# A change to a kernel

A Trainium2 kernel in Tile. Each change is traced through the code before it is run; then its result is given, and at the end why.

## The inputs

The reference program's inputs, by name, type and shape:

~~~text
L0_attn_x: float32 [1, 1024, 512]
L0_attn_Wq: float32 [4096, 512]
L0_attn_Wk: float32 [1024, 512]
L0_attn_Wv: float32 [1024, 512]
L0_attn_Wo: float32 [512, 4096]
L0_attn_q_norm_w: float32 [128]
L0_attn_k_norm_w: float32 [128]
L0_ffn_gate_w: int32 [512, 1792]
L0_ffn_gate_z: int32 [4, 1792]
L0_ffn_gate_s: float32 [4, 1792]
L0_ffn_up_w: int32 [512, 1792]
L0_ffn_up_z: int32 [4, 1792]
L0_ffn_up_s: float32 [4, 1792]
L0_ffn_down_w: int32 [1792, 512]
L0_ffn_down_z: int32 [14, 512]
L0_ffn_down_s: float32 [14, 512]
~~~

## The kernel

This version passes the check below. Lines that stand in the diff are not repeated here, as marked.

~~~python
import math
from contextlib import ExitStack
import numpy as np
import concourse.bass as bass
import concourse.tile as tile
from concourse import mybir
from concourse.masks import make_identity
from concourse._compat import with_exitstack
F32 = mybir.dt.float32
F32R = mybir.dt.float32r
F16 = mybir.dt.float16
BF16 = mybir.dt.bfloat16
I32 = mybir.dt.int32
AF = mybir.ActivationFunctionType
ALU = mybir.AluOpType
AX = mybir.AxisListType
PSUM = bass.MemoryType.PSUM
DRAM = bass.MemoryType.DRAM
P = 128
S = 1024
DM = 512
H = 32
HKV = 8
NH = 4
HD = 128
FF = 1792
NI = FF // P
NT = S // P
KT = DM // P
QB = 256
NQT = QB // P
MAGIC = 0x5F3759DF
Q_SCALE = 2.0**11
P_SCALE = 2.0**14
V_SCALE = 2.0**14
AV_LAG = 8
# ... lines 37 to 42 stand in the diff
def attention_gated_by_ffn_kernel(ctx, tc, x, gu_w, gu_z, gu_s, dn_w, dn_z, dn_s, wq, wkv, wo, qnw, knw, out):
    nc = tc.nc
    ve, se, ge, te, sp = nc.vector, nc.scalar, nc.gpsimd, nc.tensor, nc.sync
    const = ctx.enter_context(tc.tile_pool(name="const", bufs=1))
    dram = ctx.enter_context(tc.tile_pool(name="scratch", bufs=1, space=DRAM))
    psum = ctx.enter_context(tc.tile_pool(name="psum", bufs=2, space=PSUM))
    def ps2(name):
        return psum.tile([P, 2, 512], F32, tag="s", name=name)
    def ps1(tag, name):
        return psum.tile([P, 512], F32, tag=tag, name=name)
    def rsqrt_seed(v, y):
        ve.tensor_scalar(y.bitcast(I32), v.bitcast(I32), 1, None, ALU.logical_shift_right)
        ve.tensor_scalar(y.bitcast(I32), y.bitcast(I32), -1, MAGIC, ALU.mult, ALU.add)
    def rsqrt_steps(pool, v, y, name):
        t = pool.tile([P, v.shape[1]], F32, name=f"{name}_t")
        rsqrt_seed(v, y)
        yield
        for _ in range(3):
            ve.scalar_tensor_tensor(t, v, -0.5, y, ALU.mult, ALU.mult)
            ve.tensor_tensor(t, t, y, ALU.mult)
            yield
            ve.scalar_tensor_tensor(y, t, 1.5, y, ALU.add, ALU.mult)
            yield
    def split_r(src, hi, lo):
        se.copy(hi, src)
        ve.tensor_tensor(lo, src, hi.bitcast(F32), ALU.subtract)
    def mm3(ps, lhs, rhs, first, last):
        (lh, ll), (rh, rl) = lhs, rhs
        te.matmul(ps, lhsT=lh, rhs=rh, start=first, stop=False)
        te.matmul(ps, lhsT=lh, rhs=rl, start=False, stop=False)
        te.matmul(ps, lhsT=ll, rhs=rh, start=False, stop=last)
    ident = const.tile([P, P], F32, name="ident")
    make_identity(nc, ident)
    ones_bf = const.tile([P, P], BF16, name="ones_bf")
    ve.memset(ones_bf, 1.0)
    ones11 = const.tile([1, 1], F32, name="ones11")
    ve.memset(ones11, 1.0)
    rv = const.tile([P, HKV], F32, name="rv")
    wn = const.tile([P, HD], F32, name="wn")
    cs = const.tile([P, 1], F32, name="cs")
    rc = const.tile([P, 1], F32, name="rc")
    kd = [dram.tile([NT, P, 2 * HD], F16, name=f"kd{g}") for g in range(HKV)]
# ... lines 85 to 94 stand in the diff
    xtl = xp.tile([P, KT, S], F32R, name="xtl")
    wp = left.enter_context(tc.tile_pool(name="w", bufs=1))
    ffn = ExitStack()
    fp = ffn.enter_context(tc.tile_pool(name="ffn", bufs=1, side="right"))
    h = fp.tile([P, NI, S], F32, name="h")
    gp = ffn.enter_context(tc.tile_pool(name="gu", bufs=2, side="right"))
    gu_raw, gu_hl = {}, {}
    def gu_load(it):
        wi = gp.tile([P, KT, 256], I32, tag="wi", name=f"gui{it}")
# ... lines 104 to 125 stand in the diff
        cols = slice(tb * 512, tb * 512 + 512)
        for m in range(2):
            ws = slice(m * P, m * P + P)
            for j in range(KT):
                mm3(ps[:, m, :], (wh[:, j, ws], wl[:, j, ws]), (xth[:, j, cols], xtl[:, j, cols]), j == 0, j == KT - 1)
        return ps
    def gu_act(it, tb, ps):
        sg = gp.tile([P, 512], F32, tag="sg", name=f"sg{it}_{tb}")
        se.activation(sg, ps[:, 0, :], AF.Silu)
        ve.tensor_tensor(h[:, it, tb * 512 : tb * 512 + 512], sg, ps[:, 1, :], ALU.mult)
    mv = [const.tile([P, 2, 2], F32, name=f"mv{i}") for i in range(NT // 2)]
    rstd, xs, xn, xt_ps = {}, {}, {}, {}
    def ln_load(t):
        if t < NT // 2:
            xs[t] = gp.tile([P, DM], F32, tag="dsi" if t % 2 else "dzi", name=f"xs{t}")
        else:
            k = t - NT // 2
            xs[t] = h[:, NI - 2 + k // 2, (k % 2) * DM : (k % 2 + 1) * DM]
        sp.dma_start(xs[t], x[t * P : (t + 1) * P, :])
    def ln_stats(t):
        st = const.tile([P, 6], F32, tag="st", name=f"st{t}", bufs=2)
        ve.bn_stats(st, xs[t])
        ve.bn_aggr(mv[t // 2][:, t % 2, :], st)
    def ln_rstd(i):
        var = const.tile([P, 2], F32, tag="var", name=f"var{i}", bufs=2)
        ve.tensor_scalar(var, mv[i][:, :, 1], 1e-5, None, ALU.add)
        y = const.tile([P, 2], F32, name=f"rstd{i}")
        rstd[i] = y
        yield
        yield from rsqrt_steps(const, var, y, f"ln{i}")
    def ln_norm(t):
        xn[t] = gp.tile([P, DM], F32, tag="hl" if t % 2 else "hh", name=f"xn{t}")
        i = t // 2
        ve.tensor_scalar(xn[t], xs[t], mv[i][:, t % 2, 0:1], rstd[i][:, t % 2 : t % 2 + 1], ALU.subtract, ALU.mult)
    def ln_transpose(t):
        xt_ps[t] = ps1("o" if t % 2 else "m", f"xt_ps{t}").rearrange("p (j c) -> p j c", j=KT)
        src = xn[t].rearrange("p (c j) -> p j c", j=KT)
        for j in range(KT):
            te.transpose(xt_ps[t][:, j, :], src[:, j, :], ident)
# ... lines 165 to 171 stand in the diff
            if k in (1, 4):
                ln_stats(2 * a + 2 + (k == 4))
# ... lines 174 to 179 stand in the diff
        ln_load(t)
    gu_load(0)
# ... lines 182 to 195 stand in the diff
    gu_split(1)
    for t in range(4, NT):
        ln_split(t)
    gu_act(0, 0, ps)
    gu_act(1, 0, gu_products(1, 0))
    gu_load(2)
    gu_dequant(2)
# ... lines 203 to 216 stand in the diff
        tb, it = dn_steps[k]
        if it % 2 == 0:
            wi = gp.tile([P, 2, DM], I32, tag="wi", name=f"dni{k}")
            sp.dma_start(wi, dn_w[it * P : (it + 2) * P, :].rearrange("(t p) c -> p t c", p=P))
            wf = gp.tile([P, 2, DM], F32, tag="wf", name=f"dnf{k}")
            wh = gp.tile([P, 2, DM], F32R, tag="wh", name=f"dnh{k}")
            wl = gp.tile([P, 2, DM], F32R, tag="wl", name=f"dnl{k}")
            dn_raw["pair"] = (wi, wf, wh, wl)
        zi = gp.tile([P, DM], I32, tag="dzi", name=f"dnz{k}")
        si = gp.tile([P, DM], F32, tag="dsi", name=f"dns{k}")
        sp.dma_start(zi, dn_z[it].partition_broadcast(P))
        sp.dma_start(si, dn_s[it].partition_broadcast(P))
        dn_raw[k] = tuple(w[:, it % 2, :] for w in dn_raw["pair"]) + (zi, si)
    def dn_dequant(k):
        wi, wf, wh, wl, zi, si = dn_raw[k]
        ve.tensor_tensor(wf, wi, zi, ALU.subtract)
        ge.tensor_tensor(wf, wf, si, ALU.mult)
    def dn_split(k):
        tb, it = dn_steps[k]
        wi, wf, wh, wl, zi, si = dn_raw.pop(k)
        hh = gp.tile([P, 512], F32R, tag="hh", name=f"hh{k}")
        hl = gp.tile([P, 512], F32R, tag="hl", name=f"hl{k}")
# ... lines 239 to 330 stand in the diff
                mm3(ps, (xth[:, j, rows], xtl[:, j, rows]), (self.wh[:, j, :], self.wl[:, j, :]), j == 0, j == KT - 1)
            se.copy(self.f[half][:, r], ps[:, : n * HD].rearrange("p (g d) -> p g d", g=n))
# ... lines 333 to 339 stand in the diff
                for i in range(2):
                    sp.dma_start(vd[2 * self.i + i][:, t, :], v16[:, i].rearrange("p a d -> p (a d)"))
        def inverse(self, half):
            m = HT * self.n
            a = fq.tile([P, m], F32, tag="ms", name=f"ms_{self.name}_{half}")
            y = fq.tile([P, m], F32, tag="inv", name=f"inv_{self.name}_{half}")
            w = fq.tile([P, m], F32, tag="nwt", name=f"nwt_{self.name}_{half}")
            ve.tensor_scalar(a, self.ss[half].rearrange("p t g -> p (t g)"), 1.0 / HD, 1e-6, ALU.mult, ALU.add)
            rsqrt_seed(a, y)
            for step in range(3):
                c = Q_SCALE if step == 2 and self.kind == "q" else 1.0
                ge.tensor_tensor(w, a, y, ALU.mult)
                ge.tensor_tensor(w, w, y, ALU.mult)
                ge.tensor_scalar(w, w, -0.5 * c, 1.5 * c, ALU.mult, ALU.add)
                ge.tensor_tensor(y, y, w, ALU.mult)
            self.inv[half] = y
        def normalize(self, t):
            half, r, n = t // HT, t % HT, self.n
            f = self.f[half][:, r]
            ib = self.inv[half][:, n * r : n * r + n].unsqueeze(2).to_broadcast([P, n, HD])
            ge.tensor_tensor(f, f, ib, ALU.mult)
        def halves(self, t):
            f = self.f[t // HT][:, t % HT]
            n = self.n
            if self.kind == "q":
                a16 = fq.tile([P, 2, n, HD], F16, tag="a16", name=f"q16_{self.i}_{t}", bufs=3)
                hi, lo = a16[:, 0], a16[:, 1]
            else:
                a16 = fq.tile([P, 2, 2, HD], F16, tag="a16", name=f"k16_{self.i}_{t}", bufs=3)
                hi, lo = a16[:, :, 0, :], a16[:, :, 1, :]
                ve.tensor_tensor(f, f, wn.unsqueeze(1).to_broadcast([P, 2, HD]), ALU.mult)
            ve.tensor_copy(hi, f)
            ve.tensor_tensor(lo, f, hi, ALU.subtract)
            tr = fq.tile([P, 2 * n, P], F16, tag="tr", name=f"tr_{self.name}_{t}", bufs=3)
            sp.dma_start_transpose(tr, a16.rearrange("p a g d -> p (a g d)"))
            if self.kind == "q":
                sp.dma_start(qd[self.i][t], tr.rearrange("p c t -> p (c t)"))
# ... lines 377 to 398 stand in the diff
            finishing.pop(0)()
    def queue_half(p, half):
        ts = range(half * HT, half * HT + HT)
        def first(t):
            p.inverse(half)
            p.normalize(t)
        def middle(t):
            p.normalize(t)
            p.halves(t - 1)
        finishing.append(lambda: first(ts[0]))
# ... lines 409 to 429 stand in the diff
    def load_group(g):
        kT[g] = ap1.tile([P, NT, 2, P], F16, tag="kT", name=f"kT{g}")
        sp.dma_start(kT[g].rearrange("p t a k -> p t (a k)"), kd[g].rearrange("t p c -> p t c"))
        vT[g] = ap1.tile([P, NT, 2, HD], F16, tag="vT", name=f"vT{g}")
        sp.dma_start(vT[g].rearrange("p t a d -> p t (a d)"), vd[g])
    def load_queries(g, qb):
        qT[g, qb] = ap1.tile([P, NQT, 2, NH, P], F16, tag="qT", name=f"qT{g}_{qb}")
        sp.dma_start(
# ... lines 438 to 448 stand in the diff
    def relative(u):
        g, qb, hh = units[u]
        w = QB * (qb + 1)
        trel[u] = ap1.tile([P, S], F32, tag="trel", name=f"trel{u}")
        ge.tensor_scalar(trel[u][:, S - w :], nrel[:, S - w :], rc, float(SLOPES[g * NH + hh]), ALU.mult, ALU.mult)
    s_ps, pf, rows16, p16, av_ps, op_ps, later = {}, {}, {}, {}, {}, {}, []
    def scores(u, qt):
        g, qb, hh = units[u]
        w = (NQT * qb + qt + 1) * P
        ps = ps2(f"s{u}_{qt}").rearrange("p a c -> p (a c)")
        q = qT[g, qb][:, qt]
        for c0 in range(0, w, 512):
            c1 = min(w, c0 + 512)
            kt = kT[g][:, c0 // P : c1 // P]
            mm3(ps[:, c0:c1], (q[:, 0, hh, :], q[:, 1, hh, :]), (kt[:, :, 0, :], kt[:, :, 1, :]), True, True)
        s_ps[u, qt] = ps[:, :w]
    def exponentials(u, qt):
        ps = s_ps.pop((u, qt))
        w = ps.shape[1]
# ... lines 468 to 474 stand in the diff
        pf[u, qt] = p.rearrange("p (t k) -> p t k", k=P)
    def split_hi(u, qt):
        least, total, inverse, scale = rows16[u]
        if qt == 0:
# ... lines 479 to 491 stand in the diff
        )
    def values(u, part):
        g, qb, hh = units[u]
        nk = NQT * (qb + 1)
        if part == 0:
            av_ps[u] = ps1("o", f"av{u}")[:, :QB]
        ps = av_ps[u]
        per = nk // NQT
        for kt in range(part * per, part * per + per):
            c0 = max(0, kt - NQT * qb) * P
            mm3(
                ps[:, c0:],
                (vT[g][:, kt, 0, :], vT[g][:, kt, 1, :]),
                (pT[u][:, kt, 0, c0:], pT[u][:, kt, 1, c0:]),
                kt == 0,
# ... lines 507 to 514 stand in the diff
    def heads_lo(u):
# ... lines 516 to 563 stand in the diff
        if done is not None:
            heads_hi(done)
        for stage, lag in ((exponentials, 1), (split_hi, NQT + 1), (split_lo, NQT + 2)):
            if at(n - lag):
                stage(*at(n - lag))
# ... lines 569 to 589 stand in the diff
    a = {n: np.asarray(v) for n, v in inputs.items()}
    gu = np.stack([a["L0_ffn_gate_w"].reshape(P, KT, NI, P), a["L0_ffn_up_w"].reshape(P, KT, NI, P)], axis=3)
    wq = a["L0_attn_Wq"].T.reshape(P, KT, HKV, NH * HD)
    wk = a["L0_attn_Wk"].T.reshape(P, KT, HKV // 2, 2 * HD)
    wv = a["L0_attn_Wv"].T.reshape(P, KT, HKV // 2, 2 * HD)
    def pairs(n):
        return np.stack([a[f"L0_ffn_gate_{n}"].reshape(KT, NI, P), a[f"L0_ffn_up_{n}"].reshape(KT, NI, P)], axis=2).reshape(KT, NI, 2 * P)
    laid = {
        "x": a["L0_attn_x"].reshape(S, DM),
        "gu_w": gu.transpose(2, 0, 1, 3, 4).reshape(NI, P, KT, 2 * P),
        "gu_z": pairs("z"),
        "gu_s": pairs("s"),
        "dn_w": a["L0_ffn_down_w"],
        "dn_z": a["L0_ffn_down_z"],
        "dn_s": a["L0_ffn_down_s"],
        "wq": wq.transpose(2, 0, 1, 3),
        "wkv": np.concatenate([wk, wv], axis=3).transpose(2, 0, 1, 3),
        "wo": a["L0_attn_Wo"].T,
        "qnw": a["L0_attn_q_norm_w"],
        "knw": a["L0_attn_k_norm_w"],
    }
    nc = bacc.Bacc("TRN2", target_bir_lowering=False, num_devices=1)
    arrays, args = {}, []
    for name, v in laid.items():
        v = np.ascontiguousarray(v)
        arrays[f"in_{name}"] = v
        args.append(nc.dram_tensor(f"in_{name}", v.shape, mybir.dt.from_np(v.dtype), kind="ExternalInput").ap())
    args.append(nc.dram_tensor("out_y", (S, DM), F32, kind="ExternalOutput").ap())
    ET = mybir.EngineType
    with tile.TileContext(nc) as tc, tc.manual_schedule(engines={ET.PE, ET.DVE, ET.Activation, ET.Pool}):
        attention_gated_by_ffn_kernel(tc, *args)
    r = run_bass_kernel_spmd(nc, [arrays], core_ids=[0])
    return np.asarray(r.results[0]["out_y"]).reshape(1, S, DM)
~~~

## The check

Each version is built for the chip and then run in the instruction-level simulator with its race detector on. The run must end, and the outputs must be finite and agree with the reference within bounds. A version can fail by a data race, a semaphore race, a deadlock, NaN or inf, wrong values, a read of memory that it has not written, or a refusal by the build. The simulator fills memory that was never written with NaN and refuses most reads of bytes that still belong to an earlier tile. Tile gives a tile its slot at its first write; tiles of one tag take their slots in the order in which the code first writes them, while other ready work may be reordered; a deadlock over slots is found when the kernel is built.

## Change 1, to the kernel above

~~~diff
--- before.py
+++ after.py
@@ -37,6 +37,7 @@
 PF_BUFS = 5
 P16_BUFS = 4
 PT_BUFS = 4
+EARLY = 4
 _START = 2 ** (-(2 ** (-(math.log2(H) - 3))))
 SLOPES = np.array([_START * _START**i for i in range(H)], dtype=np.float32)
 @with_exitstack
@@ -85,10 +86,6 @@
     vd = [dram.tile([P, NT, 2 * HD], F16, name=f"vd{g}") for g in range(HKV)]
     qd = [dram.tile([NT, P, 2 * NH * HD], F16, name=f"qd{g}") for g in range(HKV)]
     gd = dram.tile([NT, P, DM], F32, name="gd")
-    ap1 = ctx.enter_context(tc.tile_pool(name="attn1", bufs=2))
-    nrel = ap1.tile([P, S], F32, name="nrel", bufs=1)
-    ge.iota(nrel, pattern=[[-1, S]], base=S - P, channel_multiplier=1, allow_small_or_imprecise_dtypes=True)
-    ge.affine_select(nrel, nrel, pattern=[[-1, S]], compare_op=ALU.is_ge, fill=1e20, base=S - P, channel_multiplier=1)
     left = ExitStack()
     xp = left.enter_context(tc.tile_pool(name="xnT", bufs=1))
     xth = xp.tile([P, KT, S], F32R, name="xth")
@@ -104,22 +101,27 @@
         sp.dma_start(wi, gu_w[it])
         zi = gp.tile([P, 256], I32, tag="zi", name=f"guz{it}")
         si = gp.tile([P, 256], F32, tag="si", name=f"gus{it}")
-        for gr in range(KT):
-            rows = slice(gr * 32, gr * 32 + 32)
-            sp.dma_start(zi[rows, :], gu_z[gr, it].partition_broadcast(32))
-            sp.dma_start(si[rows, :], gu_s[gr, it].partition_broadcast(32))
+        sp.dma_start(zi, gu_z[:, it].unsqueeze(1).to_broadcast([KT, P // KT, 256]))
+        sp.dma_start(si, gu_s[:, it].unsqueeze(1).to_broadcast([KT, P // KT, 256]))
         gu_raw[it] = (wi, zi, si)
-    def gu_dequant(it):
-        wi, zi, si = gu_raw.pop(it)
-        wf = gp.tile([P, KT, 256], F32, tag="wf", name=f"guf{it}")
-        ve.tensor_tensor(wf, wi, zi.unsqueeze(1).to_broadcast([P, KT, 256]), ALU.subtract)
-        ge.tensor_tensor(wf, wf, si.unsqueeze(1).to_broadcast([P, KT, 256]), ALU.mult)
-        gu_raw[it] = wf
-    def gu_split(it):
-        wh = gp.tile([P, KT, 256], F32R, tag="wh", name=f"guh{it}")
-        wl = gp.tile([P, KT, 256], F32R, tag="wl", name=f"gul{it}")
-        split_r(gu_raw.pop(it), wh, wl)
-        gu_hl[it] = (wh, wl)
+    def gu_dequant(it, half=None):
+        wi, zi, si = gu_raw[it][:3]
+        if len(gu_raw[it]) == 3:
+            wf = gp.tile([P, KT, 256], F32, tag="wf", name=f"guf{it}")
+            gu_raw[it] += (wf,)
+        wf = gu_raw[it][3]
+        c = slice(0, 256) if half is None else slice(half * P, half * P + P)
+        shape = list(wf[:, :, c].shape)
+        ve.tensor_tensor(wf[:, :, c], wi[:, :, c], zi[:, c].unsqueeze(1).to_broadcast(shape), ALU.subtract)
+        ge.tensor_tensor(wf[:, :, c], wf[:, :, c], si[:, c].unsqueeze(1).to_broadcast(shape), ALU.mult)
+    def gu_split(it, half=None):
+        if it not in gu_hl:
+            wh = gp.tile([P, KT, 256], F32R, tag="wh", name=f"guh{it}")
+            wl = gp.tile([P, KT, 256], F32R, tag="wl", name=f"gul{it}")
+            gu_hl[it] = (wh, wl)
+        c = slice(0, 256) if half is None else slice(half * P, half * P + P)
+        wh, wl = gu_hl[it]
+        split_r(gu_raw[it][3][:, :, c], wh[:, :, c], wl[:, :, c])
     def gu_products(it, tb):
         wh, wl = gu_hl[it]
         ps = ps2(f"gu_ps{it}_{tb}")
@@ -165,7 +167,7 @@
     def ln_split(t):
         cols = slice(t * P, (t + 1) * P)
         split_r(xt_ps[t], xth[:, :, cols], xtl[:, :, cols])
-    def ln_pairs(a):
+    def ln_pairs(a, extra=None):
         for t in (2 * a, 2 * a + 1):
             ln_stats(t)
         for k, _ in enumerate(ln_rstd(a)):
@@ -174,6 +176,8 @@
         for k, _ in enumerate(ln_rstd(a + 1)):
             if k in (1, 4):
                 ln_norm(2 * a + (k == 4))
+            if k == 6 and extra:
+                extra()
         for t in (2 * a + 2, 2 * a + 3):
             ln_norm(t)
     for t in range(4):
@@ -182,14 +186,15 @@
     for t in range(4, NT):
         ln_load(t)
     gu_load(1)
-    ln_pairs(0)
-    gu_dequant(0)
+    ln_pairs(0, lambda: gu_dequant(0, 0))
+    gu_dequant(0, 1)
     for t in range(4):
         ln_transpose(t)
         ln_split(t)
-    gu_split(0)
+    gu_split(0, 0)
+    gu_split(0, 1)
+    gu_dequant(1)
     ln_pairs(2)
-    gu_dequant(1)
     ps = gu_products(0, 0)
     for t in range(4, NT):
         ln_transpose(t)
@@ -203,14 +208,6 @@
     gu_act(0, 1, gu_products(0, 1))
     gu_split(2)
     gu_act(1, 1, gu_products(1, 1))
-    for it in range(2, NI):
-        if it + 1 < NI:
-            gu_load(it + 1)
-            gu_dequant(it + 1)
-        gu_act(it, 0, gu_products(it, 0))
-        if it + 1 < NI:
-            gu_split(it + 1)
-        gu_act(it, 1, gu_products(it, 1))
     dn_raw, dn_hl = {}, {}
     dn_steps = [(tb, it) for tb in range(2) for it in range(NI)]
     def dn_load(k):
@@ -239,92 +236,78 @@
         split_r(h[:, it, tb * 512 : tb * 512 + 512], hh, hl)
         split_r(wf, wh, wl)
         dn_hl[k] = (hh, hl, wh, wl)
-    projections = []
-    for k in range(2):
-        dn_load(k)
-        dn_dequant(k)
-    dn_split(0)
-    nd = len(dn_steps)
-    for k, (tb, it) in enumerate(dn_steps):
-        if it == 0:
-            if tb:
-                pair = [ps2(f"dn_ps{tb}_{i}") for i in range(2)]
-                acc = [pair[i // 2][:, i % 2, :] for i in range(4)]
-            else:
-                acc = [ps1("o" if i % 2 else "m", f"dn_ps{tb}_{i}") for i in range(4)]
-        if k + 2 < nd:
-            dn_load(k + 2)
-            dn_dequant(k + 2)
-        if k + 1 < nd:
-            dn_split(k + 1)
-        hh, hl, wh, wl = dn_hl.pop(k)
-        for i in range(4):
-            c = slice(i * P, i * P + P)
-            mm3(acc[i], (hh[:, c], hl[:, c]), (wh, wl), it == 0, it == NI - 1)
-        if it == NI - 1:
-            for i in range(4):
-                go = gp.tile([P, DM], F32, tag="sg", name=f"go{tb}_{i}")
-                se.activation(go, acc[i], AF.Silu)
-                sp.dma_start(gd[tb * 4 + i], go)
-    ffn.close()
-    fq = ctx.enter_context(tc.tile_pool(name="finish", bufs=2, side="right"))
-    qp = left.enter_context(tc.tile_pool(name="qkv", bufs=1))
+    for it in range(2, NI):
+        if it + 1 < NI:
+            gu_load(it + 1)
+            gu_dequant(it + 1)
+        else:
+            for k in range(2):
+                dn_load(k)
+                dn_dequant(k)
+        gu_act(it, 0, gu_products(it, 0))
+        if it + 1 < NI:
+            gu_split(it + 1)
+        else:
+            dn_split(0)
+        gu_act(it, 1, gu_products(it, 1))
     HT = NT // 2
-    qwb = qp.tile([P, HD], F32, name="qwb")
-    kwb = qp.tile([P, HD], F32, name="kwb")
-    sp.dma_start(qwb, qnw.partition_broadcast(P))
-    sp.dma_start(kwb, knw.partition_broadcast(P))
-    wm = qp.tile([P, 1], F32, name="wm")
-    ve.tensor_tensor(wn, qwb, kwb, ALU.mult)
-    ve.tensor_reduce(wm, wn, AX.X, ALU.max, apply_absolute_value=True)
-    ve.tensor_scalar(wm, wm, 1e-5, None, ALU.max)
-    ve.tensor_scalar(cs, wm, 1.0 / (Q_SCALE * Q_SCALE * math.sqrt(HD)), None, ALU.mult)
-    ve.reciprocal(rc, cs)
-    ve.reciprocal(wm, wm)
-    ve.tensor_scalar(wn, wn, wm, -Q_SCALE, ALU.mult, ALU.mult)
+    qwb = wp.tile([P, HD], F32, name="qwb")
+    kwb = wp.tile([P, HD], F32, name="kwb")
+    wm = wp.tile([P, 1], F32, name="wm")
+    def norm_weights():
+        sp.dma_start(qwb, qnw.partition_broadcast(P))
+        sp.dma_start(kwb, knw.partition_broadcast(P))
+        ve.tensor_tensor(wn, qwb, kwb, ALU.mult)
+        ve.tensor_reduce(wm, wn, AX.X, ALU.max, apply_absolute_value=True)
+        ve.tensor_scalar(wm, wm, 1e-5, None, ALU.max)
+        ve.tensor_scalar(cs, wm, 1.0 / (Q_SCALE * Q_SCALE * math.sqrt(HD)), None, ALU.mult)
+        ve.reciprocal(rc, cs)
+        ve.reciprocal(wm, wm)
+        ve.tensor_scalar(wn, wn, wm, -Q_SCALE, ALU.mult, ALU.mult)
+    def spare(k, name):
+        return ps2(name)[:, 0, :] if k else ps1("m", name)
     class Projection:
         def __init__(self, k, kind, i):
             self.k, self.kind, self.i, self.name = k, kind, i, f"{kind}{i}"
             self.n = NH if kind == "q" else 2
-            self.pool = qp if k % 2 else wp
             self.f, self.ss, self.inv = {}, {}, {}
         def load(self):
-            self.raw = self.pool.tile([P, KT, 512], F32, tag="raw", name=f"w{self.name}")
+            self.raw = wp.tile([P, KT, 512], F32, tag="raw", name=f"w{self.name}", bufs=2)
             sp.dma_start(self.raw, (wq if self.kind == "q" else wkv)[self.i])
         def squares(self):
             if self.kind == "kv":
-                self.sq = qp.tile([P, KT, 256], BF16, tag="sq", name=f"sq{self.i}")
+                self.sq = wp.tile([P, KT, 256], BF16, tag="sq", name=f"sq{self.i}")
                 se.activation(self.sq, self.raw[:, :, 256:512], AF.Square)
         def norms(self):
             if self.kind == "kv":
-                pn = ps2(f"n2_ps{self.i}")[:, 0, :256]
+                pn = spare(self.k, f"n2_ps{self.i}")[:, :256]
                 for j in range(KT):
                     te.matmul(pn, lhsT=ones_bf, rhs=self.sq[:, j, :], start=j == 0, stop=j == KT - 1)
-                self.al = qp.tile([P, 256], F32, tag="al", name=f"al{self.i}")
+                self.al = wp.tile([P, 256], F32, tag="al", name=f"al{self.i}")
                 ve.tensor_scalar(self.al, pn, DM / V_SCALE**2, 1e-30, ALU.mult, ALU.max)
                 rsqrt_seed(self.al, self.al)
         def scale(self):
             if self.kind == "kv":
-                pr = ps2(f"al_ps{self.i}")[:, 0, 0:2]
+                pr = spare(self.k, f"al_ps{self.i}")[:, 0:2]
                 for i in range(2):
                     te.matmul(pr[:, i : i + 1], lhsT=self.al[0:1, i * HD : (i + 1) * HD], rhs=ones11, start=True, stop=True)
-                ri = qp.tile([P, 2], F32, tag="ri", name=f"ri{self.i}")
+                ri = wp.tile([P, 2], F32, tag="ri", name=f"ri{self.i}")
                 ve.reciprocal(ri, pr)
                 ve.tensor_scalar(rv[:, 2 * self.i : 2 * self.i + 2], ri, 1.0 / P_SCALE, None, ALU.mult)
                 wv = self.raw[:, :, 256:512]
                 ve.tensor_tensor(wv, wv, self.al.unsqueeze(1).to_broadcast([P, KT, 256]), ALU.mult)
         def split(self, j):
             if j == 0:
-                self.wh = self.pool.tile([P, KT, 512], F32R, tag="wh", name=f"wh_{self.name}")
-                self.wl = self.pool.tile([P, KT, 512], F32R, tag="wl", name=f"wl_{self.name}")
+                self.wh = wp.tile([P, KT, 512], F32R, tag="wh", name=f"wh_{self.name}", bufs=2)
+                self.wl = wp.tile([P, KT, 512], F32R, tag="wl", name=f"wl_{self.name}", bufs=2)
             se.copy(self.wh[:, j], self.raw[:, j])
-            ge.tensor_tensor(self.wl[:, j], self.raw[:, j], self.wh[:, j].bitcast(F32), ALU.subtract)
+            ve.tensor_tensor(self.wl[:, j], self.raw[:, j], self.wh[:, j].bitcast(F32), ALU.subtract)
         def tile(self, t):
             n, half, r = self.n, t // HT, t % HT
             if r == 0:
                 self.f[half] = fq.tile([P, HT, n, HD], F32, tag="f", name=f"f_{self.name}_{half}", bufs=3)
                 self.ss[half] = fq.tile([P, HT, n], F32, tag="ss", name=f"ss_{self.name}_{half}", bufs=3)
-                self.jk = qp.tile([P, NH, HD], BF16, tag="jk", name=f"jk_{self.name}_{half}")
+                self.jk = wp.tile([P, NH, HD], BF16, tag="jk", name=f"jk_{self.name}_{half}")
             ps = ps1("o" if t % 2 else "m", f"ps_{self.name}_{t}")
             rows = slice(t * P, (t + 1) * P)
             for j in range(KT):
@@ -333,7 +316,7 @@
             for i in range(n):
                 se.activation(self.jk[:, i], ps[:, i * HD : (i + 1) * HD], AF.Square, accum_out=self.ss[half][:, r, i : i + 1])
             if self.kind == "kv":
-                v16 = qp.tile([P, 2, 2, HD], F16, tag="v16", name=f"v16_{self.i}_{t}", bufs=3)
+                v16 = wp.tile([P, 2, 2, HD], F16, tag="v16", name=f"v16_{self.i}_{t}", bufs=3)
                 vp = ps[:, 256:512].rearrange("p (g d) -> p g d", g=2)
                 se.copy(v16[:, :, 0, :], vp)
                 ve.tensor_tensor(v16[:, :, 1, :], vp, v16[:, :, 0, :], ALU.subtract)
@@ -377,22 +360,55 @@
             else:
                 for i in range(2):
                     sp.dma_start(kd[2 * self.i + i][t], tr[:, 2 * i : 2 * i + 2].rearrange("p c t -> p (c t)"))
+    projections = []
     for pr in range(HKV // 2):
         for kind, i in (("kv", pr), ("q", 2 * pr), ("q", 2 * pr + 1)):
             projections.append(Projection(len(projections), kind, i))
-    def prepare(p, t):
-        if t == 0:
-            p.load()
-        elif t == 1:
-            p.squares()
-        elif t == 2:
-            p.norms()
-        elif t == 3:
-            p.scale()
-        else:
-            p.split(t - 4)
-    for t in range(NT):
-        prepare(projections[0], t)
+    def prepare(k, t):
+        if k < len(projections):
+            p = projections[k]
+            if t == 0:
+                p.squares()
+            elif t == 1:
+                p.norms()
+            elif t == 2:
+                p.scale()
+            elif t < 7:
+                p.split(t - 3)
+    nd = len(dn_steps)
+    for k, (tb, it) in enumerate(dn_steps):
+        if it == 0:
+            if tb:
+                pair = [ps2(f"dn_ps{tb}_{i}") for i in range(2)]
+                acc = [pair[i // 2][:, i % 2, :] for i in range(4)]
+            else:
+                acc = [ps1("o" if i % 2 else "m", f"dn_ps{tb}_{i}") for i in range(4)]
+        if k + 2 < nd:
+            dn_load(k + 2)
+            dn_dequant(k + 2)
+        if k + 1 < nd:
+            dn_split(k + 1)
+        hh, hl, wh, wl = dn_hl.pop(k)
+        for i in range(4):
+            c = slice(i * P, i * P + P)
+            mm3(acc[i], (hh[:, c], hl[:, c]), (wh, wl), it == 0, it == NI - 1)
+        if k == 4:
+            projections[0].load()
+            projections[1].load()
+            norm_weights()
+        if k >= nd - 8:
+            prepare(0, k - nd + 8)
+        if it == NI - 1:
+            for i in range(4):
+                go = gp.tile([P, DM], F32, tag="sg", name=f"go{tb}_{i}")
+                se.activation(go, acc[i], AF.Silu)
+                sp.dma_start(gd[tb * 4 + i], go)
+    ffn.close()
+    fq = ctx.enter_context(tc.tile_pool(name="finish", bufs=2, side="right"))
+    ap1 = ctx.enter_context(tc.tile_pool(name="attn1", bufs=2, side="right"))
+    nrel = ap1.tile([P, S], F32, name="nrel", bufs=1)
+    ge.iota(nrel, pattern=[[-1, S]], base=S - P, channel_multiplier=1, allow_small_or_imprecise_dtypes=True)
+    ge.affine_select(nrel, nrel, pattern=[[-1, S]], compare_op=ALU.is_ge, fill=1e20, base=S - P, channel_multiplier=1)
     finishing = []
     def finish_step():
         if finishing:
@@ -409,21 +425,8 @@
         for t in ts[1:]:
             finishing.append(lambda t=t: middle(t))
         finishing.append(lambda: p.halves(ts[-1]))
-    for k, p in enumerate(projections):
-        for t in range(NT):
-            if k + 1 < len(projections):
-                prepare(projections[k + 1], t)
-            p.tile(t)
-            finish_step()
-            if len(finishing) > HT:
-                finish_step()
-            if t % HT == HT - 1:
-                queue_half(p, t // HT)
-    left.close()
-    ap2 = ctx.enter_context(tc.tile_pool(name="attn2", bufs=2))
-    y = ap2.tile([P, NT, DM], F32, name="y", bufs=1)
     NB = S // QB
-    units = [(g, qb, hh) for g in range(HKV) for qb in range(NB) for hh in range(NH)]
+    units = [(g, qb, hh) for g in range(HKV) for qb in reversed(range(NB)) for hh in range(NH)]
     kT, vT, qT, woh, wol = {}, {}, {}, {}, {}
     trel, pT, oT, wor = {}, {}, {}, {}
     state = {}
@@ -438,11 +441,11 @@
             qT[g, qb].rearrange("p t a g q -> p t (a g q)"), qd[g][qb * NQT : (qb + 1) * NQT].rearrange("t p c -> p t c")
         )
     def load_wo(g, i):
-        wor[g, i] = ap2.tile([P, DM], F32, tag="wor", name=f"wor{g}_{i}", bufs=2)
+        wor[g, i] = late[0].tile([P, DM], F32, tag="wor", name=f"wor{g}_{i}", bufs=2)
         sp.dma_start(wor[g, i], wo[(g * NH + i) * HD : (g * NH + i + 1) * HD, :])
     def split_wo(g, i):
-        woh[g, i] = ap2.tile([P, DM], F32R, tag="woh", name=f"woh{g}_{i}", bufs=5)
-        wol[g, i] = ap2.tile([P, DM], F32R, tag="wol", name=f"wol{g}_{i}", bufs=5)
+        woh[g, i] = late[0].tile([P, DM], F32R, tag="woh", name=f"woh{g}_{i}", bufs=5)
+        wol[g, i] = late[0].tile([P, DM], F32R, tag="wol", name=f"wol{g}_{i}", bufs=5)
         raw = wor.pop((g, i))
         se.copy(woh[g, i], raw)
         ge.tensor_tensor(wol[g, i], raw, woh[g, i].bitcast(F32), ALU.subtract)
@@ -468,7 +471,7 @@
         if qt == 0:
             rows16[u] = [ap1.tile([P, NQT], F32, tag=f"row{k}", name=f"row{k}_{u}", bufs=4) for k in range(4)]
         least, total, inverse, scale = rows16[u]
-        p = ap2.tile([P, S], F32, tag="pf", name=f"pf{u}_{qt}", bufs=PF_BUFS)[:, :w]
+        p = ap1.tile([P, S], F32, tag="pf", name=f"pf{u}_{qt}", bufs=PF_BUFS)[:, :w]
         c = slice(qt, qt + 1)
         ve.tensor_tensor_reduce(p, ps, trel[u][:, S - w :], cs, 3e38, ALU.add, ALU.min, least[:, c])
         se.activation(p, p, AF.Exp, bias=least[:, c], scale=-1.0, accum_out=total[:, c])
@@ -479,13 +482,13 @@
             ve.reciprocal(inverse, total)
             ve.tensor_scalar(scale, inverse, P_SCALE, None, ALU.mult)
         nk = pf[u, qt].shape[1]
-        p16[u, qt] = ap2.tile([P, NT, 2, P], F16, tag="p16", name=f"p16_{u}_{qt}", bufs=P16_BUFS)[:, :nk]
+        p16[u, qt] = ap1.tile([P, NT, 2, P], F16, tag="p16", name=f"p16_{u}_{qt}", bufs=P16_BUFS)[:, :nk]
         se.activation(p16[u, qt][:, :, 0, :], pf[u, qt], AF.Copy, scale=scale[:, qt : qt + 1])
     def split_lo(u, qt):
         p, h16 = pf.pop((u, qt)), p16.pop((u, qt))
         nk = p.shape[1]
         if qt == 0:
-            pT[u] = ap2.tile([P, NT, 2, QB], F16, tag="pT", name=f"pT{u}", bufs=PT_BUFS)
+            pT[u] = late[0].tile([P, NT, 2, QB], F16, tag="pT", name=f"pT{u}", bufs=PT_BUFS)
         ve.scalar_tensor_tensor(h16[:, :, 1, :], p, rows16[u][3][:, qt : qt + 1], h16[:, :, 0, :], ALU.mult, ALU.subtract)
         sp.dma_start_transpose(
             pT[u][:, :nk, :, qt * P : qt * P + P].rearrange("p t a q -> p (t a) q"), h16.rearrange("p t a k -> p (t a k)")
@@ -507,8 +510,8 @@
                 kt == nk - 1,
             )
     def heads_hi(u):
-        oh = ap2.tile([P, QB], F32R, tag="oh", name=f"oh{u}", bufs=9)
-        ol = ap2.tile([P, QB], F32R, tag="ol", name=f"ol{u}", bufs=9)
+        oh = late[0].tile([P, QB], F32R, tag="oh", name=f"oh{u}", bufs=9)
+        ol = late[0].tile([P, QB], F32R, tag="ol", name=f"ol{u}", bufs=9)
         g = units[u][0]
         se.activation(oh, av_ps[u], AF.Copy, scale=rv[:, g : g + 1])
         oT[u] = (oh, ol)
@@ -516,48 +519,59 @@
         oh, ol = oT[u]
         g = units[u][0]
         ve.scalar_tensor_tensor(ol, av_ps.pop(u), rv[:, g : g + 1], oh.bitcast(F32), ALU.mult, ALU.subtract)
+    def block(b):
+        return units[b * NH][:2]
+    nb = len(units) // NH
     def out_proj(b, i, part):
-        g, qb = divmod(b, NB)
         if part == 0:
-            op_ps[b, i] = ps1("m", f"op{b}_{i}")
+            op_ps[b, i] = last_ps[:, i, :] if b == nb - 1 else ps1("m", f"op{b}_{i}")
         oh, ol = oT[b * NH + part]
+        g = block(b)[0]
         cols = slice(i * P, i * P + P)
         mm3(op_ps[b, i], (oh[:, cols], ol[:, cols]), (woh[g, part], wol[g, part]), part == 0, part == NH - 1)
+    gates = {}
+    def gate_and_residual(b):
+        g, qb = block(b)
+        gx = fq.tile([P, 2, NQT, DM], F32, tag="f", name=f"gx{qb}", bufs=3)
+        t0 = qb * NQT
+        sp.dma_start(gx[:, 0], gd[t0 : t0 + NQT].rearrange("t p c -> p t c"))
+        sp.dma_start(gx[:, 1], x[t0 * P : (t0 + NQT) * P, :].rearrange("(t p) c -> p t c", p=P))
+        gates[b] = gx
+        for i in range(NQT):
+            ge.tensor_tensor(y_[0][:, t0 + i, :], y_[0][:, t0 + i, :], gx[:, 0, i], ALU.mult)
+            ge.tensor_tensor(y_[0][:, t0 + i, :], y_[0][:, t0 + i, :], gx[:, 1, i], ALU.add)
     def accumulate(b, i):
-        g, qb = divmod(b, NB)
+        g, qb = block(b)
         ps = op_ps.pop((b, i))
         t = qb * NQT + i
+        yt = y_[0][:, t, :]
         if g == 0:
-            ve.tensor_copy(y[:, t, :], ps)
+            ve.tensor_copy(yt, ps)
+        elif g < HKV - 1:
+            ve.tensor_tensor(yt, yt, ps, ALU.add)
         else:
-            ve.tensor_tensor(y[:, t, :], y[:, t, :], ps, ALU.add)
-        if g == HKV - 1:
-            gt = ap2.tile([P, DM], F32, tag="wor", name=f"gt{t}", bufs=2)
-            xt = ap2.tile([P, DM], F32, tag="xt", name=f"xt{t}", bufs=1)
-            sp.dma_start(gt, gd[t])
-            sp.dma_start(xt, x[t * P : (t + 1) * P, :])
-            ve.tensor_tensor(gt, gt, y[:, t, :], ALU.mult)
-            ve.tensor_tensor(gt, gt, xt, ALU.add)
+            gt = gates[b][:, 0, i]
+            ve.tensor_tensor(gt, gt, ps, ALU.mult)
+            ve.tensor_tensor(gt, gt, yt, ALU.add)
             sp.dma_start(out[t * P : (t + 1) * P, :], gt)
     order = [(u, qt) for u in range(len(units)) for qt in range(NQT)]
     nn, BS = len(order), NH * NQT
+    late, y_ = [], []
     def at(n):
         return order[n] if 0 <= n < nn else None
-    load_group(0)
-    load_queries(0, 0)
-    relative(0)
-    for n in range(nn + AV_LAG + BS + 2):
+    def step(n):
+        nonlocal last_ps
         if n < nn:
             u, qt = order[n]
             g, qb, hh = units[u]
             if qt == 0 and u + 1 < len(units):
                 relative(u + 1)
             if qt == 0 and hh == 1:
-                if qb + 1 < NB:
-                    load_queries(g, qb + 1)
+                if qb:
+                    load_queries(g, qb - 1)
                 elif g + 1 < HKV:
                     load_group(g + 1)
-                    load_queries(g + 1, 0)
+                    load_queries(g + 1, NB - 1)
             scores(u, qt)
         done = at(n - AV_LAG - 1)
         done = done[0] if done and done[1] == NQT - 1 else None
@@ -569,21 +583,56 @@
         if done is not None:
             heads_lo(done)
         b, r = divmod(n - AV_LAG - BS - 2, BS)
-        if 0 <= b < len(units) // NH and r % NH == NH - 1:
+        if 0 <= b < nb - 1 and r % NH == NH - 1:
             accumulate(b, r // NH)
         finish_step()
         if at(n - AV_LAG):
             values(*at(n - AV_LAG))
         m = n - AV_LAG - BS - 1
         b, r = divmod(m, BS)
-        if 0 <= b < len(units) // NH:
+        if 0 <= b < nb - 1:
             out_proj(b, *divmod(r, NH))
+        if done is not None and done // NH == nb - 1:
+            if done % NH == 0:
+                last_ps = ps2("op_last")
+            for i in range(NQT):
+                out_proj(nb - 1, i, done % NH)
+                if done % NH == NH - 1:
+                    accumulate(nb - 1, i)
+        b, r = divmod(n - AV_LAG, BS)
+        if r == 0 and nb - NB <= b < nb:
+            gate_and_residual(b)
         w, r = divmod(m + 8, NB * BS)
         if 0 <= w < HKV and r < 4:
             load_wo(w, r)
         w, r = divmod(m + 2, NB * BS)
         if 0 <= w < HKV and r < 4:
             split_wo(w, r)
+    last_ps = None
+    early = 0
+    for k, p in enumerate(projections):
+        if k + 2 < len(projections):
+            projections[k + 2].load()
+        if k == len(projections) - 1:
+            load_group(0)
+            load_queries(0, NB - 1)
+            relative(0)
+        for t in range(NT):
+            prepare(k + 1, t)
+            p.tile(t)
+            finish_step()
+            if len(finishing) > HT:
+                finish_step()
+            if t % HT == HT - 1:
+                queue_half(p, t // HT)
+            if k == len(projections) - 1 and t >= NT - EARLY:
+                step(early)
+                early += 1
+    left.close()
+    late.append(ctx.enter_context(tc.tile_pool(name="attn2", bufs=2)))
+    y_.append(late[0].tile([P, NT, DM], F32, name="y", bufs=1))
+    for n in range(early, nn + AV_LAG + 2):
+        step(n)
 def kernel(**inputs):
     import concourse.bacc as bacc
     from concourse.bass_utils import run_bass_kernel_spmd
~~~

### Trace

1. The diff, in order.
   - `EARLY = 4`, a constant.
   - `ap1` and `nrel` (with its iota and select) move from before the FFN to after `ffn.close()`, on the right side.
   - `gu_load`: four row-block DMAs each for `zi` and `si` become one broadcast DMA each.
   - `gu_dequant` and `gu_split` gain column halves; `ln_pairs` gains a callback; `gu_dequant(1)` moves ahead of `ln_pairs(2)`.
   - The gu loop's last trip starts the down projection.
   - Pool `qp` goes; its tags enter `wp`, with `raw`, `wh`, `wl` at bufs=2. Weight norms and projection 0's preparation move into the dn loop. `spare` picks tag "m" or "s". `split` moves its subtract from Pool to DVE.
   - `units` runs `qb` from 3 down to 0; `pf` and `p16` move to `ap1`; other `ap2` tiles come from `late[0]`.
   - Gating moves to `gate_and_residual`; the last block uses `last_ps` (tag "s").
   - Four attention steps run inside the last projection.

2. Does `zi` receive the right rows? `gu_z` is [4, 14, 256]; `gu_z[:, it]` is [4, 256], then [4, 1, 256], broadcast to [4, 32, 256]. Flattened row order is 32*gr + r, which is what the removed row blocks wrote: partitions 32gr to 32gr+31. The source may repeat, the destination is named once, and the SBUF side steps partitions in dim 0 only. The destination has two dims [128, 256] and the source three, with 32768 elements each. No printed line shows whether the builder demands equal rank, so a small risk of refusal stays.

3. Are the halves of `wf` complete before they are read? `ln_rstd` yields once, then the seed yield, then 3*2: k = 0..7, so k == 6 occurs and `extra` runs `gu_dequant(0, 0)` on columns 0..127. `gu_dequant(0, 1)` follows with 128..255. `len(gu_raw[it]) == 3` makes one `wf`. `gu_split(0, 0)` and `(0, 1)` write both halves of one `wh`/`wl` pair before `gu_products(0, 0)`. Slots: guf0 and guf1 take both "wf" slots; guf2 is written after `gu_split(0)`. It closes.

4. Can the dn start inside the gu loop deadlock? At it=13, dni0 takes gui12's slot, whose dequant was in trip 11. dnf0 takes guf12's, read by `gu_split(12)` in trip 11. `dn_split(0)` writes dnh0 in guh12's slot; the products of 12 were issued in trip 12. It reads `h[:, 0, 0:512]`, written by `gu_act(0, 0)`. At k=0 dnf2 takes guf13's slot, already split; dnh2, at k=1, takes guh13's after `gu_products(13, 1)`. At k=2 dnf4 needs dnf0, last read by `dn_split(1)` at k=0. Every release is earlier in program order, so no cycle.

5. Preparation of projection 0. nd=28: loads come at k=4, `prepare(0, 0..7)` at k=20..27. `norms` and `scale` take "m"; the tb=0 accumulators there were read at k=13, while tb=1 uses both "s" pairs. `prepare` t=3..6 gives split 0..3, all KT pieces. `wn`, `cs`, `rc` are written at k=4, before `relative` or `halves` reads them.

6. Rotation of `raw`, `wh`, `wl`. At trip k, `projections[k + 2].load()` reuses the raw of projection k, whose last split ran in trip k−1 (or k=26 of the dn loop). wh of k+1 reuses that of k−1, whose matmuls ended in trip k−1. The DVE subtract has SBUF operands from partition 0 and is legal.

7. Space in FFN, KiB per partition: `xp` 32; `wp` raw 16, wh 16, wl 16, sq 2, al 1, jk 1, v16 3, qwb and kwb 1 = 56; `h` 56; `gp` 4*8 + 2*2 + 5*4 = 56; const about 2. Total about 202, against about 208 by the Trainium skill's SBUF page. The margin is near 6. The older version held `ap1` 36.5, xp 32, wp 24, 112 and const 2, about 206.5.
   Projection: 2 + 32 + 56 + `fq` (f 24, a16 6, tr 6, small 0.6) 36.6 + `ap1` (nrel 4, kT/vT/qT/trel 32, rows 0.5, pf 20, p16 16) 72.5 = 199. Attention: 2 + 36.6 + 72.5 + `late` (y 16, wor 4, woh/wol 20, pT 32, oh/ol 18) 90 = 201. All fit.

8. Do early steps touch `late[0]` while it is empty? n=0..3: `split_lo` has lag NQT+2=4, first at n=4. At n=3, `divmod(m + 8, 32)` = divmod(−6, 32) = (−1, 26), so no `load_wo`; `split_wo` is also negative; `heads_hi` needs n ≥ 10. At n=3 `split_hi(0, 0)` reads `total`, whose two columns exponentials wrote at n=1 and n=2. Closed.

9. Data for the early steps: `load_group(0)` and `load_queries(0, NB - 1)` at k=11 read kd[0] and vd[0] from kv0, and qd[0] from projection 1; their finishing entries were popped long before. At n=2 `load_queries(0, 2)` follows the same rows. Group 7's queries load near the end of group 6, after the remaining finishing entries drain in `step`. Those entries use `fq`, not the closed `wp`.
   PSUM: scores use "s", the last projection "o"/"m". Score n needs slot n−2, read by exponentials in step n−1.

10. Reversed `qb`: `block(b)` reads the unit tuple, so `accumulate` and the gate name the right t. For b=28..31 the gate runs at n=8b+8; block b−4, the same qb in group 6, accumulated last at n=8(b−4)+25=8b−7. So y holds groups 0..6. Then y = y*gate + x, and `gt*ps + yt` equals gate*(sum) + x. The fourth `gx` at n=256 reuses b=28's slot, last read after n=249. Its 8192 bytes equal the widest `f`.

11. Tail. Steps end at n=265. Block 30: `out_proj` n=257..264, accumulates at 261 and 265, inside the range. Block 31: done=124 at n=258, after the last scores (255) and exponentials (256), so `ps2("op_last")` gets a slot; each i has its own 512-column bank, as the Trainium skill's PSUM page requires for interleaved groups with a start flag. done=127 comes at n=264, which accumulates both. `nonlocal last_ps` binds, since `last_ps = None` stands in the enclosing function. Nothing drops off the end.

12. Forecast: no fault follows from the printed lines. The riskiest new access is the early attention inside the last projection, closed by the lag of 4 on `split_lo` matching `EARLY = 4`. What remains is the rank mismatch of step 2, a possible refusal by the build. A pass is expected.

Verdict before the run: it passes the check (chance of passing: 84 in 100).

### Result

The version passed the check.

## Why change 1 passed

A near version deadlocked:

~~~text
DeadlockException: Deadlock detected!
Tile wq1_2089 (needed by I-2090, InstDMACopy from kernel.py::274) is waiting for a slot of tag 'raw' of pool 'w' (bufs=2); all of that tag's slots are held by wkv0_1425, wq0_1427.
Tile n2_ps0_1902 (needed by I-1903, InstMatmult from kernel.py::283) is waiting for a slot of tag 's' of pool 'psum' (bufs=2); all of that tag's slots are held by dn_ps1_0_1686, dn_ps1_1_1687.
Tile dnz26_1980 (needed by I-1982, InstDMACopy from kernel.py::224) is waiting for a slot of tag 'dzi' of pool 'gu' (bufs=2); all of that tag's slots are held by dnz24_1916, dnz25_1947.
[cut]
~~~

From that version to this one:

~~~diff
--- before.py
+++ after.py
@@ -265,4 +265,6 @@
         ve.reciprocal(wm, wm)
         ve.tensor_scalar(wn, wn, wm, -Q_SCALE, ALU.mult, ALU.mult)
+    def spare(k, name):
+        return ps2(name)[:, 0, :] if k else ps1("m", name)
     class Projection:
         def __init__(self, k, kind, i):
@@ -279,5 +281,5 @@
         def norms(self):
             if self.kind == "kv":
-                pn = ps2(f"n2_ps{self.i}")[:, 0, :256]
+                pn = spare(self.k, f"n2_ps{self.i}")[:, :256]
                 for j in range(KT):
                     te.matmul(pn, lhsT=ones_bf, rhs=self.sq[:, j, :], start=j == 0, stop=j == KT - 1)
@@ -287,5 +289,5 @@
         def scale(self):
             if self.kind == "kv":
-                pr = ps2(f"al_ps{self.i}")[:, 0, 0:2]
+                pr = spare(self.k, f"al_ps{self.i}")[:, 0:2]
                 for i in range(2):
                     te.matmul(pr[:, i : i + 1], lhsT=self.al[0:1, i * HD : (i + 1) * HD], rhs=ones11, start=True, stop=True)
~~~

The place most easily broken is projection 0's preparation, which this change moves into the down loop. With `prepare(0, k - nd + 8)`, `norms` runs at k=21 and `scale` at k=22. The tb=1 accumulators, `pair = [ps2(f"dn_ps{tb}_{i}") for i in range(2)]`, hold both slots of tag "s" from k=14 until their `AF.Silu` reads at k=27.

The near version called `ps2(f"n2_ps{self.i}")` there. Its message says tile n2_ps0, needed by InstMatmult I-1903, waits for tag 's' with both slots held by dn_ps1_0 and dn_ps1_1. Those slots free only after the down matmuls of k=22 to 27, which follow the norms matmul in code order on the tensor engine; `manual_schedule` names that engine, so the order is likely kept. The waits for 'raw' and 'dzi' likely follow from this one.

Here `return ps2(name)[:, 0, :] if k else ps1("m", name)` sends projection 0 to "m". That tag's tb=0 accumulators were read at k=13, and tb=1 uses only "s". Later projections take "s" once the down loop has ended. The rule, from the message and the code: a new tile cannot take a slot whose release needs work that comes later on the in-order engine that first writes the tile.

On a chip. No chip run of this version is shown, and a pass in the simulator leaves that open.

The trace in hindsight. The forecast was right. Step 5 decided it: `norms` and `scale` take "m", whose accumulators were read at k=13, while tb=1 holds both "s" pairs. It did not spell out the deadlock that "s" would give. The recount agrees: k=20..27 for the preparation, 202 KiB in the FFN, steps up to n=265, the gate at n=8b+8. Step 12 named the early attention as the riskiest access, but the near run broke at the place step 5 closed. The pass settles step 2's open doubt: the build took the broadcast source with its extra dimension.

To carry over. When work that takes a PSUM tile is moved into a loop whose accumulators stay open for many trips, list which tag those accumulators hold at that trip and check that the moved tile's tag has a slot released earlier in program order.
